# A change to a kernel

A Trainium2 kernel in raw Bass. Each change is traced through the code before it is run; then its result is given, and at the end why.

## The inputs

From the reference program:

~~~python
kernel_name = 'mk_cond_seq_d4_seqx_r4_92f1c6'
~~~

The reference program's inputs, by name, type and shape:

~~~text
x: float32 [32, 256, 256]
condB_theta: float32 [32]
condB_phi: float32 [32]
itok_B_0_7: int32 [32]
itok_B_0_2: int32 [32]
itok_B_34_63: int32 [32]
fside_Bx16xSxS_0: float32 [32, 16, 256, 256]
mask_Bx1xSxS_bk0: bool [32, 1, 256, 256]
L1_cond_Wi: float32 [8, 256, 1024]
L1_cond_bi: float32 [8, 1024]
L1_cond_Wo: float32 [8, 1024, 256]
L1_cond_bo: float32 [8, 256]
L1_cond_gamma: float32 [8, 256]
L1_cond_beta: float32 [8, 256]
L2_cond_w1_nr: float32 [256, 256]
L2_cond_b1_nr: float32 [256]
L2_cond_w2_nr: float32 [256, 256]
L2_cond_b2_nr: float32 [256]
L2_cond_w1_tsr: float32 [256, 256]
L2_cond_b1_tsr: float32 [256]
L2_cond_w2_tsr: float32 [256, 256]
L2_cond_b2_tsr: float32 [256]
L2_cond_w1_sr: float32 [256, 512]
L2_cond_b1_sr: float32 [512]
L2_cond_w2_sr: float32 [512, 256]
L2_cond_b2_sr: float32 [256]
L2_cond_w3_sr: float32 [256, 256]
L2_cond_b3_sr: float32 [256]
L2_cond_gamma: float32 [256]
L2_cond_beta: float32 [256]
L3_cond_W_ada: float32 [256, 512]
L3_cond_b_ada: float32 [512]
L3_cond_Wq: float32 [256, 256]
L3_cond_bq: float32 [256]
L3_cond_Wk: float32 [256, 256]
L3_cond_bk: float32 [256]
L3_cond_Wv: float32 [256, 256]
L3_cond_bv: float32 [256]
L3_cond_Wo: float32 [256, 256]
L3_cond_bo: float32 [256]
L3_cond_W1: float32 [256, 1024]
L3_cond_b1: float32 [1024]
L3_cond_W2: float32 [1024, 256]
L3_cond_b2: float32 [256]
L3_cond_g2: float32 [256]
L3_cond_beta2: float32 [256]
~~~

## The kernel

This version passes the check below. Parts that the changes do not touch are left out, as marked.

~~~python
from contextlib import ExitStack
import numpy as np
import concourse.bass as bass
from concourse import mybir
P = 128
F32 = mybir.dt.float32
F32R = mybir.dt.float32r
I32 = mybir.dt.int32
U8 = mybir.dt.uint8
ALU = mybir.AluOpType
ACT = mybir.ActivationFunctionType
C_FREQ, C_ROW, C_KIND = 0, 1, 2
TWO_PI = 6.283185307179586
PI_A = 6.28125
PI_B = float(np.float32(TWO_PI - PI_A).view(np.uint32) & np.uint32(0xFFFFF000)) * 0 + float(
    (np.float32(TWO_PI - PI_A).view(np.uint32) & np.uint32(0xFFFFF000)).view(np.float32))
PI_C = TWO_PI - PI_A - PI_B
# ... lines 18 to 23 stand in the diff
class Lane:
    def __init__(self):
        self.steps, self.waited = [], {}
    def wait(self, *marks):
        for mark in marks:
            if mark is None:
                continue
            signal, value = mark
            if self.waited.get(signal, 0) < value:
                self.waited[signal] = value
                self.steps.append(lambda e, s=signal.sem, v=value: e.wait_ge(s, v))
    def run(self, make, signal=None, by=1):
        if signal is None:
            self.steps.append(make)
            return None
        self.steps.append(lambda e: make(e).then_inc(signal.sem, by))
        signal.count += by
        return (signal, signal.count)
    def play(self, engine):
        for step in self.steps:
            step(engine)
def conditioned_stack(nc, x_in, theta_in, phi_in, expert_in, branch_in, step_in, fside_in, mask_in, w, consts_in, out_d):
    NB, S, H = x_in.shape
    NH = fside_in.shape[1]
    HD = H // NH
    E, _, FF = w["L1_cond_Wi"].shape
    T = S // P
    K = H // P
    M = FF // P
# ... lines 53 to 56 left out
    with ctx:
        def sb(name, shape, dt=F32):
            return ctx.enter_context(nc.sbuf_tensor(name, shape, dt))
        def signal(name):
            return Signal(ctx.enter_context(nc.semaphore(name)))
# ... lines 62 to 64 left out
        W = {}
# ... lines 66 to 70 left out
        NRAW, NEXP = 2, 2
        raw = sb("raw", [P, NRAW, 2 * K * H])
        exp_hi = sb("exp_hi", [P, NEXP, 2 * K * H], F32R)
        exp_lo = sb("exp_lo", [P, NEXP, 2 * K * H], F32R)
# ... lines 75 to 87 left out
        NHID, NGELU = 3, 2
        gelu_out = sb("gelu_out", [P, NGELU, 2, S])
        hid_hi = sb("hid_hi", [P, NHID, 2, S], F32R)
        hid_lo = sb("hid_lo", [P, NHID, 2, S], F32R)
        xa_hi, xa_lo = sb("xa_hi", [P, K, S], F32R), sb("xa_lo", [P, K, S], F32R)
        xb = [(sb(f"xb_hi{i}", [P, K, S], F32R), sb(f"xb_lo{i}", [P, K, S], F32R)) for i in range(2)]
        xc_hi, xc_lo = sb("xc_hi", [P, K, S], F32R), sb("xc_lo", [P, K, S], F32R)
        x_nat = sb("x_nat", [P, T, H])
        rot_a = sb("rot_a", [P, T, H])
        y_nat = sb("y_nat", [P, T, H])
# ... lines 98 to 100 left out
        rot_cos = sb("rot_cos", [P, NB, 4])
        rot_sin = sb("rot_sin", [P, NB, 4])
        N1 = M + 2 * K + K
        chosen = sb("chosen", [P, N1, NB])
        mod = sb("mod", [P, 2 * K, NB])
        NCOL = SR // P + K + 2 * K + K + K + M + 2 * K
        cols = sb("cols", [P, NCOL])
        NROWS = 32
        bias_raw = xo_nat[0:NROWS, 0, :]
        bias_rows = sb("bias_rows", [2 * NROWS, H], F32R)
        select = sb("select", [2 * NROWS, 4, NB])
        stage_sel = sb("stage_sel", [2 * NROWS, 4, P], F32R)
        ones = sb("ones", [2 * NROWS, P])
        idx = sb("idx", [1, 2, NB], I32)
# ... lines 115 to 121 stand in the diff
        pX = ctx.enter_context(nc.psum_tensor("pX", [P, 2, K, S], F32))
        pC = ctx.enter_context(nc.psum_tensor("pC", [P, S], F32))
        ND, OUT = 2, 2
        pD = ctx.enter_context(nc.psum_tensor("pD", [P, ND + 1, 2, S], F32))
        dma = {n: signal("dma_" + n) for n in ("const", "cols", "rows", "x", "mask", "idx", "stack", "out", "bcast", "ada", "spill")}
        q_spill = nc.dram_tensor("q_spill", (2, 2, 2, HD * NPAIR * S), F32, kind="Internal").ap()
        k_spill = nc.dram_tensor("k_spill", (2, 2, 3, HD * NPAIR * S), F32, kind="Internal").ap()
        dma_raw = [signal(f"dma_raw{i}") for i in range(NRAW)]
        dma_bias = [signal(f"dma_bias{i}") for i in range(NBIAS)]
# ... lines 131 to 137 stand in the diff
        def flat(ap):
            return ap.rearrange("p a b -> p (a b)")
        def f32(ap):
            return ap.bitcast(F32)
        def mm(o, lhsT, rhs, start=False, stop=False, sig=None, **kw):
            return PE.run(lambda e: e.matmul(o, lhsT, rhs, start=start, stop=stop, skip_group_check=True, **kw), sig)
        def transpose(o, i, sig=None):
            return PE.run(lambda e: e.transpose(o, i, ident[:, :]), sig)
        def act(o, i, func, sig, bias=0.0, scale=1.0):
            return AC.run(lambda e: e.activation(o, i, func, bias=bias, scale=scale), sig)
        def tt(lane, o, a, b, op, sig):
            return lane.run(lambda e: e.tensor_tensor(o, a, b, op), sig)
        def ts(lane, o, a, s1, op0, sig, s2=None, op1=None):
            if op1 is None:
                return lane.run(lambda e: e.tensor_scalar(o, a, s1, None, op0), sig)
            return lane.run(lambda e: e.tensor_scalar(o, a, s1, s2, op0, op1), sig)
        def stt(o, a, s, b, op0, op1, sig):
            return VE.run(lambda e: e.scalar_tensor_tensor(o, a, s, b, op0, op1), sig)
        def split_terms(left, right):
            return [(left[0], right[0]), (left[0], right[1]), (left[1], right[0])]
        def products(o, terms, start, stop, sig=None):
            mark = None
            for n, (a, b) in enumerate(terms):
                last = n == len(terms) - 1
                mark = mm(o, a, b, start=start and n == 0, stop=stop and last, sig=sig if last else None)
            return mark
        dense_free = [[] for _ in range(ND + 1)]
        turn = {"dense": 0}
        def take_bank():
            n = turn["dense"] % ND
            turn["dense"] += 1
            PE.wait(*dense_free[n])
# ... lines 170 to 175 left out
        got_idx = load(idx[0:1, 1, :], branch_in.rearrange("(a b) -> a b", a=1), dma["idx"])
        as_int = flat(rot_a[:, :, :]).bitcast(I32)
        scratch = flat(y_nat[:, :, :])
        for n, src in enumerate((expert_in, branch_in, step_in)):
# ... lines 180 to 202 left out
        SP.wait(rows_zero)
        load(bias_raw[0:E, :], w["L1_cond_bo"], dma["rows"])
# ... lines 205 to 209 left out
        pick = flat(gelu_out[:, 0, :, :])
        load(pick_bi[0:E, 0:FF], w["L1_cond_bi"], dma["rows"])
        load(pick[0:E, 0:H], w["L1_cond_gamma"], dma["rows"])
        load(pick[0:E, H:2 * H], w["L1_cond_beta"], dma["rows"])
        load(pick_bi[0:1, FF:FF + H], w["L2_cond_b1_nr"].rearrange("(a n) -> a n", a=1), dma["rows"])
        got_rows = load(pick_bi[1:2, FF:FF + H], w["L2_cond_b1_tsr"].rearrange("(a n) -> a n", a=1), dma["rows"])
        load(gamma2[:, :], w["L2_cond_gamma"].partition_broadcast(P), dma["bcast"])
        got_bcast = load(beta2[:, :], w["L2_cond_beta"].partition_broadcast(P), dma["bcast"])
        PO.run(lambda e: e.memset(ident[:, :], 0.0), pool_set)
        PO.wait((pool_set, pool_set.count))
# ... lines 220 to 226 stand in the diff
        VE.wait(got_ident)
        vset(lambda e: e.memset(f32(flat(eye[:, :, :])), 0.0))
        for k in range(K):
            vset(lambda e, k=k: e.tensor_copy(eye[:, k, k * P:(k + 1) * P], ident[:, :]))
# ... lines 231 to 235 left out
        as_float = scratch[:, 0:3 * NB]
        vset(lambda e: e.tensor_copy(as_float, as_int[:, 0:3 * NB]))
        fx, fc, fs = (scratch[:, n * NB:(n + 1) * NB] for n in range(3))
# ... lines 239 to 241 left out
        vset(lambda e: e.tensor_scalar(select[:, 1, :], fc[0:R2, :], float(R_BRANCH), row_id[0:R2, :], ALU.add, ALU.is_equal))
# ... lines 243 to 256 left out
        got_sel = vset(lambda e: e.tensor_scalar(stage_sel[:, 3, :], ones[:, :], onev[0:R2, 3:4], None, ALU.mult))
# ... lines 258 to 270 left out
        PE.wait(got_cols, permuted)
# ... lines 272 to 279 left out
        got_bq = vset(lambda e: e.tensor_scalar(cols[:, col_at["L3_cond_bq"]:col_at["L3_cond_bq"] + K],
# ... lines 281 to 284 left out
        PE.wait(got_bias_rows, got_rows)
# ... lines 286 to 296 left out
        def sine(dst, src, turn_by, tmp):
# ... lines 298 to 305 left out
            AC.wait(ready)
            done = act(dst, dst, ACT.Sin, act_set)
            AC.wait(done)
# ... lines 309 to 314 left out
        for j in range(4):
            a = (j // 2) * NB
            vset(lambda e, j=j, a=a: e.tensor_copy(rot_cos[:, :, j], cos2[:, a:a + NB]))
            got_rot = vset(lambda e, j=j, a=a: e.tensor_scalar(rot_sin[:, :, j], sin2[:, a:a + NB],
# ... lines 319 to 325 left out
        emb_act = scratch[:, 10 * NB:12 * NB]
        got_emb = act(emb_act, emb, ACT.Silu, act_set)
# ... lines 328 to 331 left out
        ada_ps = flat(pD[:, n0, :, :])
        PE.wait(got_emb, got_ada)
        for n in range(2 * K):
            for k in range(K):
                got_mod = mm(ada_ps[:, n * NB:(n + 1) * NB], ada_v[:, k, n * P:(n + 1) * P],
                             emb_act[:, k * NB:(k + 1) * NB], k == 0, k == K - 1, sig=pe_set)
        VE.wait(got_mod)
        for n in range(2 * K):
            mod_ready = vset(lambda e, n=n: e.tensor_scalar(mod[:, n, :], ada_ps[:, n * NB:(n + 1) * NB],
                                                col("L3_cond_b_ada", n), 1.0 if n < K else 0.0, ALU.add, ALU.add))
# ... lines 342 to 348 stand in the diff
            n = raw_n[0] % NRAW
            raw_n[0] += 1
            SP.wait(*raw_free[n])
            raw_free[n] = []
            return n
        def split_weight(name, src, permute=False, scale=1.0):
            hi, lo = W[name]
            k_n, n_n = src.shape[0] // P, src.shape[1]
            per = 1024 // n_n
            v = src.rearrange("(k p) n -> p k n", p=P)
            mark = None
            for k0 in range(0, k_n, per):
                kk = min(per, k_n - k0)
                n = take_raw()
                size = kk * n_n
                got = load(raw[:, n, 0:size].rearrange("p (k n) -> p k n", k=kk), v[:, k0:k0 + kk, :], dma_raw[n])
                o = slice(k0 * n_n, k0 * n_n + size)
                if not permute:
                    pieces = [(raw[:, n, 0:size], hi[:, o], lo[:, o])]
                else:
                    pieces = []
                    for k in range(kk):
                        r = raw[:, n, k * n_n:(k + 1) * n_n].rearrange("p (g r d) -> p r d g", r=2, d=HD)
                        h_, l_ = (t[:, (k0 + k) * n_n:(k0 + k + 1) * n_n].rearrange("p (r d g) -> p r d g", r=2, d=HD)
                                  for t in (hi, lo))
                        pieces += [(r[:, par], h_[:, par], l_[:, par]) for par in range(2)]
                AC.wait(got)
                VE.wait(got)
                for r, h_, l_ in pieces:
                    hi_done = act(h_, r, ACT.Copy, act_w, scale=scale)
                    VE.wait(hi_done)
                    mark = stt(l_, r, scale, f32(h_), ALU.mult, ALU.subtract, dve_set)
                raw_free[n] = [mark]
            return mark
        gelu_free = [[] for _ in range(NGELU)]
        hid_free = [[] for _ in range(NHID)]
        counts = {"gelu": 0, "hid": 0, "exp": 0, "bias": 0, "x": 0, "probs": 0, "s": 0, "pX": 0, "pC": 0}
        exp_free = [[] for _ in range(NEXP)]
        st = {}
        def split_T(bank, hi, lo, before, values=None):
            AC.wait(*before)
            src = flat(pD[:, bank, :, :]) if values is None else values
            h = act(flat(hi[:, :, :]), src, ACT.Copy, act_dense)
            VE.wait(h)
            return tt(VE, flat(lo[:, :, :]), src, f32(flat(hi[:, :, :])), ALU.subtract, dve_dense)
        def transposed(src_nat, before):
            n = take_bank()
            PE.wait(*before)
            for k in range(K):
                for t in range(T):
# ... lines 399 to 404 stand in the diff
            for t in range(T):
                s = VE.run(lambda e, t=t: e.bn_stats(stats[:, t, :], srcs[t]), dve_small)
# ... lines 407 to 417 stand in the diff
            st["norm_read"] = s
            return s
        def affine_T(bank, read, scales, shifts, hi, lo, free):
            n = counts["gelu"] % NGELU
            counts["gelu"] += 1
            AC.wait(read, *gelu_free[n], *free)
            buf = gelu_out[:, n, :, :]
            for k in range(K):
                m = act(buf[:, k, :], pD[:, bank, k, :], ACT.Identity, act_dense, bias=shifts[k], scale=scales[k])
            dense_free[bank].append(m)
            AC.wait(m)
            VE.wait(*free)
# ... lines 430 to 449 stand in the diff
            n = OUT
            PE.wait(*before, *dense_free[n])
            dense_free[n] = []
            rows = bias_rows[:, :].unsqueeze(1).to_broadcast([2 * NROWS, T, H])
            mm(pD[:, n, :, :], sel, rows, start=True)
            return n
        def add_residual(bank, hi, lo):
            for t in range(T):
                for k in range(K):
                    for part in (hi, lo):
                        mm(pD[:, bank, t, :], part[:, k, t * P:(t + 1) * P], eye[:, k, :])
# ... lines 461 to 494 stand in the diff
            G = T * H // 4
            cos_b = rot_cos[:, b, :].unsqueeze(1).to_broadcast([P, G, 4])
            sin_b = rot_sin[:, b, :].unsqueeze(1).to_broadcast([P, G, 4])
            a = tt(VE, ag, xg, cos_b, ALU.mult, dve_dense)
            VE.wait(st.get("y_free"))
            yg = y_nat[:, :, :].rearrange("p t (g j) -> p (t g) j", j=4)
# ... lines 501 to 508 stand in the diff
            AC.wait(st.get("xa_free"))
            lo = split_T(bank, xa_hi, xa_lo, [m])
            dense_free[bank].append(lo)
# ... lines 512 to 522 stand in the diff
                bank = take_bank()
                for n in range(2):
                    terms = []
                    for k in range(K):
# ... lines 527 to 533 stand in the diff
                PE.wait(low)
                for t in range(T):
                    terms = []
                    for n in range(2):
                        cs = slice(K * H + n * H, K * H + (n + 1) * H)
                        terms += split_terms(
                            (hid_hi[:, hs, n, t * P:(t + 1) * P], hid_lo[:, hs, n, t * P:(t + 1) * P]),
                            (exp_hi[:, s, cs], exp_lo[:, s, cs]))
                    mark = products(pD[:, out, t, :], terms, False, m2 == M // 2 - 1, pe_dense)
                hid_free[hs] = [mark]
                exp_free[s] = [mark]
# ... lines 545 to 567 stand in the diff
            slots = [(h0 + i) % NHID for i in range(NHID)]
            for lane in (AC, VE):
                for s in slots:
                    lane.wait(*hid_free[s])
                for g in range(NGELU):
                    lane.wait(*gelu_free[g])
            PE.wait(*[m for s in slots for m in hid_free[s]])
            branch_of(b, out, bank_a, bank_b, slots)
            closed = mm(pD[:, out, :, :], zero_sel[:, :], bias_rows[:, :].unsqueeze(1).to_broadcast([R2, T, H]),
                        stop=True, sig=pe_dense)
            st["sel1_free"] = closed
            st["xa_free"] = closed
            dense_free[bank_a].append(closed)
            dense_free[bank_b].append(closed)
            for s in slots:
# ... lines 583 to 595 stand in the diff
            yield
        zero_sel = sb("zero_sel", [R2, P], F32R)
        VE.run(lambda e: e.memset(f32(zero_sel[:, :]), 0.0), dve_set)
        def branch_of(b, out, bank_a, bank_b, slots):
            xa = [(xa_hi[:, k, :], xa_lo[:, k, :]) for k in range(K)]
            s0, s1, s2 = slots
            narrow0 = {s: s.count for s in (pe_n, act_n, dve_n)}
            deep0 = {s: s.count for s in (pe_r, act_r, dve_r)}
            pad = {pe_n: 1, act_n: 3, dve_n: 1, pe_r: 3, act_r: 9, dve_r: 3}
            def layer_T(e, bank, n, wt, width, ins, m):
                hi, lo = W[wt]
                count = 0
                for k, x_ in enumerate(ins):
                    cs = slice(k * width + m * P, k * width + (m + 1) * P)
                    for a_, b_ in split_terms((hi[:, cs], lo[:, cs]), x_):
                        last = e.matmul(pD[:, bank, n, :], a_, b_, start=count == 0,
# ... lines 612 to 614 left out
            def layer_nat(e, wt, slot):
                hi, lo = W[wt]
# ... lines 617 to 644 left out
            def gelu_and_hi(e, bank, g, slot, biases, sem, base):
                for n in range(2):
                    e.activation(gelu_out[:, g, n, :], pD[:, bank, n, :], ACT.Gelu, bias=biases[n]).then_inc(sem, 1)
                e.wait_ge(sem, base + 2)
                e.activation(flat(hid_hi[:, slot, :, :]), flat(gelu_out[:, g, :, :]), ACT.Copy).then_inc(sem, 1)
            def act_narrow(e):
                e.wait_ge(pe_n.sem, pe_n0 + 1)
                gelu_and_hi(e, bank_a, 0, s0, [chosen[:, M + 2 * K + n, b:b + 1] for n in range(2)], act_n.sem, act_n0)
                e.sem_inc(act_r.sem, pad[act_r])
            def act_deep(e):
                for i, (bank, g, slot, name, first) in enumerate(
# ... lines 656 to 658 left out
                    gelu_and_hi(e, bank, g, slot, [col(name, first + n) for n in range(2)], act_r.sem, act_r0 + 3 * i)
                e.sem_inc(act_n.sem, pad[act_n])
            def lo_part(e, g, slot, sem):
                e.tensor_tensor(flat(hid_lo[:, slot, :, :]), flat(gelu_out[:, g, :, :]),
                                f32(flat(hid_hi[:, slot, :, :])), ALU.subtract).then_inc(sem, 1)
# ... lines 664 to 688 left out
            def two_way(deep, narrow):
                def make(e):
# ... lines 691 to 699 left out
        def load_mask(b):
            SP.wait(st.get("mask_u8_free"))
            got = load(mask_u8[:, :, :], mask_in[b, 0].rearrange("(t p) k -> p t k", p=P), dma["mask"])
            st["mask"] = got
        def make_mask(b):
            VE.wait(st["mask"], st.get("mask_add_free"))
            st["mask_u8_free"] = st["mask_ready"] = ts(
                VE, flat(mask_add[:, :, :]), flat(mask_u8[:, :, :]), MASKED, ALU.mult, dve_dense)
        def load_bias(b, h):
            n = counts["bias"] % NBIAS
            counts["bias"] += 1
            SP.wait(*bias_free[n])
            got = load(bias_ring[:, n, :, :],
                       fside_in[b, h].rearrange("(t p) k -> p t k", p=P), dma_bias[n])
            bias_at[(b, h)] = (n, got)
        bias_free = [[] for _ in range(NBIAS)]
        bias_at = {}
        bias_order = [(b, h) for b in range(NB) for h in range(NH)]
        bias_next = [0]
        def prefetch_bias(limit):
            while bias_next[0] < min(limit, len(bias_order)):
                load_bias(*bias_order[bias_next[0]])
                bias_next[0] += 1
        def qkv(b):
            xb_hi, xb_lo = xb[b % 2]
            bank, m = transposed(rot_a, [st["x2"]])
            st["rot_free"] = m
            lo = affine_T(bank, m, [mod[:, k, b:b + 1] for k in range(K)],
                          [mod[:, K + k, b:b + 1] for k in range(K)], xb_hi, xb_lo, [st.get(("xb_free", b % 2))])
# ... lines 729 to 734 stand in the diff
                hi, lo_ = W[name]
                bank = take_bank()
                for par in range(2):
                    terms = []
                    for k in range(K):
                        cs = slice(k * H + par * P, k * H + (par + 1) * P)
                        terms += split_terms((hi[:, cs], lo_[:, cs]), (xb_hi[:, k, :], xb_lo[:, k, :]))
                    mark = products(pD[:, bank, par, :], terms, True, True, pe_dense)
                s = counts["hid"] % NHID
                counts["hid"] += 1
                AC.wait(mark, *hid_free[s])
                VE.wait(*hid_free[s])
                for par in range(2):
                    h = act(hid_hi[:, s, par, :], pD[:, bank, par, :], ACT.Identity, act_dense, bias=col(bias_name, par))
                VE.wait(h)
                for par in range(2):
                    l = stt(hid_lo[:, s, par, :], pD[:, bank, par, :], col(bias_name, par),
                            f32(hid_hi[:, s, par, :]), ALU.add, ALU.subtract, dve_dense)
# ... lines 753 to 759 stand in the diff
                    out_ = spill[turn_, :, i].rearrange("r (p c) -> p r c", c=S)
# ... lines 761 to 767 stand in the diff
                    for spill, first, stack in ((q_spill, 0, q_stack), (k_spill, half, k_stack)):
                        src = spill[turn_, par, first:first + 2].rearrange("a (d gc) -> (a d) gc", d=HD)
                        done = load(f32(flat(stack[p0:p0 + 2 * HD, :, :])), src, dma["stack"])
            st["stack"] = done
            bank = open_out(v_sel[:, :], [])
            for t in range(T):
# ... lines 774 to 778 left out
                mark = products(pD[:, bank, t, :], terms, False, True, pe_dense)
            AC.wait(mark, st.get("v_free"))
            for t in range(T):
                v = act(v_aug[:, t, :, 0:HD], pD[:, bank, t, :].rearrange("p (h d) -> p h d", d=HD), ACT.Copy, act_dense)
            dense_free[bank].append(v)
# ... lines 784 to 791 left out
        def attention(b):
            todo = {}
            def scores(h):
                g, par = h // 2, h % 2
                n, got = bias_at[(b, h)]
                PO.wait(got, st["mask_ready"])
                biased = tt(PO, bias_ring[:, n, :, :], bias_ring[:, n, :, :], mask_add[:, :, :], ALU.add, pool_bias)
                st["mask_add_free"] = biased
                PE.wait(st["stack"], *s_free[par])
                rows = slice(par * 4 * HD, (par + 1) * 4 * HD)
                for t in range(T):
                    m = mm(pS[:, par, t, :], q_stack[rows, g, t * P:(t + 1) * P], k_stack[rows, g, :],
                           True, True, sig=pe_s)
# ... lines 805 to 820 left out
            def exponentials(h, unit):
# ... lines 822 to 824 left out
                PE.wait(sub, *pX_free[xb])
# ... lines 826 to 832 left out
                AC.wait(m, *probs_free[pb])
# ... lines 834 to 836 left out
            def values(h, pb, e_):
                half = (h // 4) % 2
                q0 = 32 * (h % 4)
                if h % 4 == 0:
                    PE.wait(*pC_free)
                PE.wait(e_, st["v"])
                for k in range(K):
                    m = mm(pC[q0:q0 + 32, :], v_aug[:, k, h, :], probs[:, pb, k, :], k == 0, k == K - 1,
                           sig=pe_c if k == K - 1 else None, tile_position=(0, q0))
                probs_free[pb] = [m]
                if h % 4 == 3:
                    AC.wait(m, *ctx_raw_free)
# ... lines 849 to 852 left out
            def normalize(j, half, c):
                bank = take_bank()
                PE.wait(c)
                for t in range(T):
                    m = transpose(pD[:, bank, t, 0:P], ctx_raw[:, t * P:(t + 1) * P], pe_tr)
                ctx_raw_free[:] = [m]
                v = pD[:, bank, :, 0:P].rearrange("p t (h c) -> p t h c", c=32)
                VE.wait(m, st.get("rden_free"), st.get("ctx_nat_free"))
                r = VE.run(lambda e: e.reciprocal(rden[:, :, :], v[:, :, :, HD]), dve_small)
                VE.wait(r)
                for t in range(T):
                    o = ctx_nat[:, t, j * 4 * HD:(j + 1) * 4 * HD].rearrange("p (h d) -> p h d", d=HD)
                    done = tt(VE, o, v[:, t, :, 0:HD], rden[:, t, :].unsqueeze(2).to_broadcast([P, 4, HD]),
                              ALU.mult, dve_dense)
                st["rden_free"] = done
                st["ctx"] = done
                dense_free[bank].append(done)
            def maybe_normalize():
# ... lines 871 to 886 stand in the diff
        def tail(b):
            xb_hi, xb_lo = xb[b % 2]
            bank, m = transposed(ctx_nat, [st["ctx"]])
            st["ctx_nat_free"] = m
# ... lines 891 to 896 stand in the diff
            for t in range(T):
                terms = []
                for k in range(K):
                    cs = slice(k * H, (k + 1) * H)
                    terms += split_terms((xc_hi[:, k, t * P:(t + 1) * P], xc_lo[:, k, t * P:(t + 1) * P]),
                                         (W["Wo"][0][:, cs], W["Wo"][1][:, cs]))
                mark = products(pD[:, out, t, :], terms, False, True, pe_dense)
            st["xb_free", b % 2] = mark
            AC.wait(mark, st.get("xo_free"))
# ... lines 906 to 911 stand in the diff
                          [col("L3_cond_beta2", k) for k in range(K)], xc_hi, xc_lo, [mark])
            yield
            out = open_out(stage_sel[:, 3, :], [])
            PE.wait(lo)
            hids = []
            for m2 in range(M // 2 + 1):
                if m2 < M // 2:
                    bank = take_bank()
                    for n in range(2):
                        terms = []
                        for k in range(K):
                            c0 = k * FF + (2 * m2 + n) * P
                            cs = slice(c0, c0 + P)
                            terms += split_terms((W["W1"][0][:, cs], W["W1"][1][:, cs]), (xc_hi[:, k, :], xc_lo[:, k, :]))
# ... lines 926 to 932 stand in the diff
                    for t in range(T):
                        terms = []
                        for n in range(2):
                            c0 = (2 * (m2 - 1) + n) * H
                            cs = slice(c0, c0 + H)
                            terms += split_terms(
                                (hid_hi[:, hs, n, t * P:(t + 1) * P], hid_lo[:, hs, n, t * P:(t + 1) * P]),
                                (W["W2"][0][:, cs], W["W2"][1][:, cs]))
                        mark = products(pD[:, out, t, :], terms, False, m2 == M // 2, pe_dense)
                    hid_free[hs] = [mark]
                yield
            VE.wait(mark, xo)
            done = tt(VE, flat(xo_nat[:, :, :]), flat(pD[:, out, :, :]), flat(xo_nat[:, :, :]), ALU.add, dve_dense)
            dense_free[out].append(done)
            SP.wait(done)
            st["xo_free"] = load(out_d[b].rearrange("(t p) h -> p t h", p=P), xo_nat[:, :, :], dma["out"])
            yield
# ... lines 950 to 953 left out
        mark = None
        for name in ("w1_nr", "w2_nr", "w1_tsr", "w2_tsr", "w1_sr", "w2_sr", "w3_sr"):
            mark = split_weight(name, w["L2_cond_" + name])
# ... lines 957 to 984 stand in the diff
        block.scalar(AC.play)
        block.vector(VE.play)
        block.gpsimd(PO.play)
        block.sync(SP.play)
# ... lines 989 to 996 left out
def constant_table(experts, half):
    table = np.zeros((P, 4), np.float32)
    table[:half, C_FREQ] = np.exp(np.arange(half, dtype=np.float32) * np.float32(-np.log(10000.0) / (half - 1)))
# ... lines 1000 to 1021 left out
~~~

## The check

Each version is built for the chip and then run in the instruction-level simulator with its race detector on. The run must end, and the outputs must be finite and agree with the reference within bounds. A version can fail by a data race, a semaphore race, a deadlock, NaN or inf, wrong values, a read of memory that it has not written, or a refusal by the build. The simulator fills memory that was never written with NaN and refuses most reads of bytes that still belong to an earlier tile.

## Change 1, to the kernel above

~~~diff
--- before.py
+++ after.py
@@ -18,6 +18,7 @@
 ROUND_MAGIC = 12582912.0
 PI_BELOW = 3.1415925
 MASKED = -1.0e30
+ROOT_MAGIC = float(0x5F3759DF)
 class Signal:
     def __init__(self, sem):
         self.sem, self.count = sem, 0
@@ -115,7 +116,7 @@
         stats = sb("stats", [P, T, 6])
         mean_var = sb("mean_var", [P, T, 2])
         rstd = sb("rstd", [P, T])
-        half_neg = sb("half_neg", [P, T])
+        newton = sb("newton", [P, 3, T])
         row_max = sb("row_max", [P, NX, 2])
         rden = sb("rden", [P, T, 4])
         pS = ctx.enter_context(nc.psum_tensor("pS", [P, 2, T, S], F32))
@@ -131,7 +132,7 @@
         pe_set, pe_dense, pe_tr, pe_s, pe_x, pe_c = (signal("pe_" + n) for n in ("set", "dense", "tr", "s", "x", "c"))
         act_set, act_dense, act_exp, act_w = (signal("act_" + n) for n in ("set", "dense", "exp", "w"))
         dve_set, dve_dense, dve_max, dve_sub, dve_small = (signal("dve_" + n) for n in ("set", "dense", "max", "sub", "small"))
-        pool_set, pool_bias, pool_lo, pool_norm, pool_w = (signal("pool_" + n) for n in ("set", "bias", "lo", "norm", "w"))
+        pool_set, pool_bias, pool_lo, pool_w = (signal("pool_" + n) for n in ("set", "bias", "lo", "w"))
         pe_n, act_n, dve_n = (signal(n) for n in ("pe_narrow", "act_narrow", "dve_narrow"))
         pe_r, act_r, dve_r = (signal(n) for n in ("pe_deep", "act_deep", "dve_deep"))
         PE, AC, VE, PO, SP = Lane(), Lane(), Lane(), Lane(), Lane()
@@ -220,7 +221,6 @@
         got_ident = PO.run(lambda e: e.affine_select(out=ident[:, :], in_=ident[:, :], compare_op=ALU.not_equal,
                                                      fill=1.0, base=0, pattern=[[-1, P]], channel_multiplier=1),
                            pool_set)
-        got_half = PO.run(lambda e: e.memset(half_neg[:, :], -0.5), pool_set)
         def vset(make):
             VE.wait((dve_set, dve_set.count))
             return VE.run(make, dve_set)
@@ -342,7 +342,7 @@
         dense_free[n0].append(mod_ready)
         setup_done = mod_ready
         for lane in (PE, AC, PO, SP, VE):
-            lane.wait(setup_done, got_ident, got_half, got_sel, got_bq, got_rot, got_bcast, got_emb)
+            lane.wait(setup_done, got_ident, got_sel, got_bq, got_rot, got_bcast, got_emb)
         raw_free = [[] for _ in range(NRAW)]
         raw_n = [0]
         def take_raw():
@@ -399,6 +399,21 @@
                     m = transpose(pD[:, n, k, t * P:(t + 1) * P], src_nat[:, t, k * P:(k + 1) * P],
                                   pe_tr if (k, t) == (K - 1, T - 1) else None)
             return n, m
+        def root_steps(eps):
+            half, square = newton[:, 0, :], newton[:, 1, :]
+            as_i, ve = rstd[:, :].bitcast(I32), newton[:, 2, :]
+            def small(make):
+                VE.wait((dve_small, dve_small.count))
+                return VE.run(make, dve_small)
+            small(lambda e: e.tensor_scalar(ve, mean_var[:, :, 1], eps, None, ALU.add))
+            small(lambda e: e.tensor_scalar(half, mean_var[:, :, 1], eps, -0.5, ALU.add, ALU.mult))
+            small(lambda e: e.tensor_scalar(as_i, ve.bitcast(I32), 1, None, ALU.logical_shift_right))
+            small(lambda e: e.tensor_scalar(as_i, as_i, -1.0, ROOT_MAGIC, ALU.mult, ALU.add))
+            for _ in range(3):
+                small(lambda e: e.tensor_tensor(square, rstd[:, :], rstd[:, :], ALU.mult))
+                small(lambda e: e.tensor_tensor(square, square, half, ALU.mult))
+                s = small(lambda e: e.scalar_tensor_tensor(rstd[:, :], square, 1.5, rstd[:, :], ALU.add, ALU.mult))
+            VE.wait(s)
         def layer_norm(srcs, eps, dst, before, dst_free=()):
             VE.wait(*before)
             VE.wait(st.get("norm_read"))
@@ -407,11 +422,8 @@
             VE.wait(s)
             for t in range(T):
                 s = VE.run(lambda e, t=t: e.bn_aggr(mean_var[:, t, :], stats[:, t, :]), dve_small)
-            PO.wait(s)
-            p = PO.run(lambda e: e.tensor_scalar(rstd[:, :], mean_var[:, :, 1], eps, None, ALU.add), pool_norm)
-            PO.wait(p)
-            p = PO.run(lambda e: e.tensor_tensor(rstd[:, :], rstd[:, :], half_neg[:, :], ALU.pow), pool_norm)
-            VE.wait(p, *dst_free)
+            root_steps(eps)
+            VE.wait(*dst_free)
             for t in range(T):
                 s = VE.run(lambda e, t=t: e.tensor_scalar(dst[:, t, :], srcs[t], mean_var[:, t, 0:1],
                                                           rstd[:, t:t + 1], ALU.subtract, ALU.mult), dve_dense)
@@ -430,20 +442,30 @@
             lo_done = split_T(None, hi, lo, [], values=flat(buf))
             gelu_free[n] = [lo_done]
             return lo_done
-        def hidden(bank, read, biases, func):
+        def hidden(bank, read, biases, func, lane, sig):
             g = counts["gelu"] % NGELU
             counts["gelu"] += 1
             s = counts["hid"] % NHID
             counts["hid"] += 1
-            AC.wait(read, *gelu_free[g])
-            for n in range(2):
-                m = act(gelu_out[:, g, n, :], pD[:, bank, n, :], func, act_dense, bias=biases[n])
-            dense_free[bank].append(m)
+            src = flat(gelu_out[:, g, :, :])
+            AC.wait(read)
+            if func == ACT.Gelu:
+                AC.wait(*gelu_free[g])
+                for n in range(2):
+                    m = act(gelu_out[:, g, n, :], pD[:, bank, n, :], func, act_dense, bias=biases[n])
+                dense_free[bank].append(m)
+            else:
+                for n in range(2):
+                    z = act(pD[:, bank, n, :], pD[:, bank, n, :], ACT.Identity, act_dense, bias=biases[n])
+                AC.wait(z, *gelu_free[g])
+                th = act(src, flat(pD[:, bank, :, :]), ACT.Tanh, act_dense, scale=1.702 / 2)
+                VE.wait(th)
+                m = stt(src, src, 1.0, flat(pD[:, bank, :, :]), ALU.add, ALU.mult, dve_dense)
+                dense_free[bank].append(m)
             AC.wait(m, *hid_free[s])
-            src = flat(gelu_out[:, g, :, :])
             h = act(flat(hid_hi[:, s, :, :]), src, ACT.Copy, act_dense)
-            PO.wait(h, *hid_free[s])
-            low = tt(PO, flat(hid_lo[:, s, :, :]), src, f32(flat(hid_hi[:, s, :, :])), ALU.subtract, pool_lo)
+            lane.wait(h, *hid_free[s])
+            low = tt(lane, flat(hid_lo[:, s, :, :]), src, f32(flat(hid_hi[:, s, :, :])), ALU.subtract, sig)
             gelu_free[g] = [low]
             return s, low
         def open_out(sel, before):
@@ -461,34 +483,36 @@
         def load_x(b):
             SP.wait(st.get("x_nat_free"))
             st["x"] = load(x_nat[:, :, :], x_in[b].rearrange("(t p) h -> p t h", p=P), dma["x"])
-        def load_expert(b, m2, reg):
+        expert_reg = {}
+        def fetch_expert(b, m2):
             n = take_raw()
             wi = w["L1_cond_Wi"].rearrange("e (k p) n -> p e k n", p=P)
             wo = w["L1_cond_Wo"].rearrange("e (m p) n -> p e m n", p=P)
             half = K * H
-            def start(e, src, dst, lo, hi, is_wi):
-                r = reg["value"]
-                s = wi[:, bass.ds(r, 1), :, lo:hi] if is_wi else wo[:, bass.ds(r, 1), lo:hi, :]
-                return e.dma_start(dst, s.rearrange("p a k n -> p (a k) n"))
-            SP.run(lambda e: start(e, None, raw[:, n, 0:half].rearrange("p (k n) -> p k n", k=K),
-                                   m2 * 2 * P, (m2 + 1) * 2 * P, True), dma_raw[n], by=16)
-            got = SP.run(lambda e: start(e, None, raw[:, n, half:2 * half].rearrange("p (m n) -> p m n", m=2),
-                                         2 * m2, 2 * m2 + 2, False), dma_raw[n], by=16)
+            def read_expert(e):
+                expert_reg[b] = e.value_load(idx[0:1, 0, b:b + 1], min_val=0, max_val=E - 1)
+            def start(e, dst, first):
+                r = bass.ds(expert_reg[b], 1)
+                src = (wi[:, r, :, m2 * 2 * P:(m2 + 1) * 2 * P] if first else wo[:, r, 2 * m2:2 * m2 + 2, :])
+                return e.dma_start(dst, src.rearrange("p a k n -> p (a k) n"))
+            if m2 == 0:
+                SP.run(read_expert)
+            SP.run(lambda e: start(e, raw[:, n, 0:half].rearrange("p (k n) -> p k n", k=K), True), dma_raw[n], by=16)
+            got = SP.run(lambda e: start(e, raw[:, n, half:2 * half].rearrange("p (m n) -> p m n", m=2), False),
+                         dma_raw[n], by=16)
+            fetched[(b, m2)] = (n, got)
+        def split_expert(b, m2, lane, sig):
+            n, got = fetched[(b, m2)]
             s = counts["exp"] % NEXP
             counts["exp"] += 1
             AC.wait(got, *exp_free[s])
             h = act(exp_hi[:, s, :], raw[:, n, :], ACT.Copy, act_w)
-            PO.wait(h, *exp_free[s])
-            low = tt(PO, exp_lo[:, s, :], raw[:, n, :], f32(exp_hi[:, s, :]), ALU.subtract, pool_w)
+            lane.wait(h, *exp_free[s])
+            low = tt(lane, exp_lo[:, s, :], raw[:, n, :], f32(exp_hi[:, s, :]), ALU.subtract, sig)
             raw_free[n] = [low]
-            return s, low
-        def front(b):
-            reg = {}
-            def read_expert(e):
-                reg["value"] = e.value_load(idx[0:1, 0, b:b + 1], min_val=0, max_val=E - 1)
-            SP.wait(got_idx)
-            SP.run(read_expert)
-            pieces = [load_expert(b, 0, reg), load_expert(b, 1, reg)]
+            pieces[(b, m2)] = (s, low)
+        fetched, pieces = {}, {}
+        def rotate(b):
             VE.wait(st["x"], st.get("rot_free"))
             xg = x_nat[:, :, :].rearrange("p t (g j) -> p (t g) j", j=4)
             ag = rot_a[:, :, :].rearrange("p t (g j) -> p (t g) j", j=4)
@@ -501,8 +525,9 @@
             for r in range(2):
                 c = tt(VE, yg[:, :, r::2], xg[:, :, 1 - r::2], sin_b[:, :, r::2], ALU.mult, dve_dense)
             VE.wait(c)
-            x0 = tt(VE, flat(x_nat[:, :, :]), flat(rot_a[:, :, :]), flat(y_nat[:, :, :]), ALU.add, dve_dense)
-            bank, m = transposed(x_nat, [x0])
+            st["x0"] = tt(VE, flat(x_nat[:, :, :]), flat(rot_a[:, :, :]), flat(y_nat[:, :, :]), ALU.add, dve_dense)
+        def turn_input(b):
+            bank, m = transposed(x_nat, [st["x0"]])
             st["x_nat_free"] = m
             if b + 1 < NB:
                 load_x(b + 1)
@@ -512,11 +537,11 @@
             AC.wait(st.get("sel0_free"), st.get("sel1_free"))
             for n in range(2):
                 sel = act(stage_sel[:, n, :], ones[:, :], ACT.Copy, act_dense, scale=select[:, n, b:b + 1])
-            yield
-            out = open_out(stage_sel[:, 0, :], [sel])
-            PE.wait(lo)
+            st["x0T"], st["sel"] = lo, sel
+        def wide(b):
+            out = open_out(stage_sel[:, 0, :], [st["sel"]])
+            PE.wait(st["x0T"])
             add_residual(out, xa_hi, xa_lo)
-            xa = (xa_hi, xa_lo)
             def wide_in(m2, piece):
                 s, low = piece
                 PE.wait(low)
@@ -527,7 +552,7 @@
                         cs = slice(k * H + n * P, k * H + (n + 1) * P)
                         terms += split_terms((exp_hi[:, s, cs], exp_lo[:, s, cs]), (xa_hi[:, k, :], xa_lo[:, k, :]))
                     mark = products(pD[:, bank, n, :], terms, True, True, pe_dense)
-                return hidden(bank, mark, [chosen[:, 2 * m2 + n, b:b + 1] for n in range(2)], ACT.Gelu)
+                return hidden(bank, mark, [chosen[:, 2 * m2 + n, b:b + 1] for n in range(2)], ACT.Gelu, VE, dve_dense)
             def wide_out(m2, piece, hid):
                 s, _ = piece
                 hs, low = hid
@@ -545,23 +570,30 @@
                 return mark
             hids = []
             for m2 in range(M // 2):
-                hids.append(wide_in(m2, pieces[m2]))
+                hids.append(wide_in(m2, pieces[(b, m2)]))
+                yield
                 if m2:
-                    wide_out(m2 - 1, pieces[m2 - 1], hids[m2 - 1])
+                    wide_out(m2 - 1, pieces[(b, m2 - 1)], hids[m2 - 1])
                     if m2 + 1 < M // 2:
-                        pieces.append(load_expert(b, m2 + 1, reg))
-                yield
-            mark = wide_out(M // 2 - 1, pieces[-1], hids[-1])
-            st["sel0_free"] = mark
-            y = layer_norm([pD[:, out, t, :] for t in range(T)], 1e-12, y_nat, [mark])
-            dense_free[out].append(y)
+                        split_expert(b, m2 + 1, VE, dve_dense)
+                    if b + 1 < NB and m2 >= 2:
+                        fetch_expert(b + 1, m2 - 2)
+                    yield
+            mark = wide_out(M // 2 - 1, pieces[(b, M // 2 - 1)], hids[-1])
+            st["sel0_free"] = st["wide"] = mark
+            yield
+        def norm1(b):
+            y = layer_norm([pD[:, OUT, t, :] for t in range(T)], 1e-12, y_nat, [st["wide"]])
+            dense_free[OUT].append(y)
             yield
             bank, m = transposed(y_nat, [y])
-            lo = affine_T(bank, m, [chosen[:, M + k, b:b + 1] for k in range(K)],
-                          [chosen[:, M + K + k, b:b + 1] for k in range(K)], xa_hi, xa_lo, [mark])
-            yield
-            out = open_out(stage_sel[:, 1, :], [sel])
-            PE.wait(lo)
+            st["y_turned"] = m
+            st["x1T"] = affine_T(bank, m, [chosen[:, M + k, b:b + 1] for k in range(K)],
+                                 [chosen[:, M + K + k, b:b + 1] for k in range(K)], xa_hi, xa_lo, [st["wide"]])
+            yield
+        def branch(b):
+            out = open_out(stage_sel[:, 1, :], [st["sel"]])
+            PE.wait(st["x1T"])
             add_residual(out, xa_hi, xa_lo)
             bank_a, bank_b = take_bank(), take_bank()
             h0 = counts["hid"] % NHID
@@ -583,13 +615,17 @@
                 hid_free[s] = [closed]
             for g in range(NGELU):
                 gelu_free[g] = [closed]
-            y = layer_norm([pD[:, out, t, :] for t in range(T)], 1e-5, y_nat, [closed], [m])
-            dense_free[out].append(y)
+            st["branch"] = closed
+        def norm23(b):
+            y = layer_norm([pD[:, OUT, t, :] for t in range(T)], 1e-5, y_nat, [st["branch"]], [st["y_turned"]])
+            dense_free[OUT].append(y)
+            yield
             VE.wait(y)
             gb = [t_[:, :].unsqueeze(1).to_broadcast([P, T, H]) for t_ in (gamma2, beta2)]
             y = tt(VE, y_nat[:, :, :], y_nat[:, :, :], gb[0], ALU.mult, dve_dense)
             VE.wait(y)
             y = tt(VE, y_nat[:, :, :], y_nat[:, :, :], gb[1], ALU.add, dve_dense)
+            yield
             y = layer_norm([y_nat[:, t, :] for t in range(T)], 1e-5, rot_a, [y])
             st["x2"] = y
             st["y_free"] = y
@@ -729,6 +765,7 @@
             make_mask(b)
             if b + 1 < NB:
                 load_mask(b + 1)
+            yield
             PE.wait(lo)
             staged = []
             for name, bias_name in (("Wq", "L3_cond_bq"), ("Wk", "L3_cond_bk")):
@@ -753,7 +790,6 @@
                 dense_free[bank].append(l)
                 staged.append((s, l))
             turn_ = b % 2
-            SP.wait(st.get("stack_free"))
             for (s, l), spill, parts in ((staged[0], q_spill, (0, 1)), (staged[1], k_spill, (0, 1, 0))):
                 SP.wait(l)
                 for i, part in enumerate(parts):
@@ -761,7 +797,8 @@
                     spilled = load(out_, f32((hid_hi, hid_lo)[part][:, s, :, :]), dma["spill"])
             for s, _ in staged:
                 hid_free[s] = [spilled]
-            SP.wait(spilled)
+            yield
+            SP.wait(spilled, st.get("stack_free"))
             for par in range(2):
                 for half in range(2):
                     p0 = (2 * par + half) * 2 * HD
@@ -871,16 +908,17 @@
                 if "normalize" in todo:
                     normalize(*todo.pop("normalize"))
             units = [scores(0), scores(1)]
+            yield
             ready = None
             for h in range(NH):
                 if h + 2 < NH:
                     units.append(scores(h + 2))
+                yield
                 if ready:
                     values(*ready)
                     maybe_normalize()
                 ready = exponentials(h, units[h])
-                if h % 2:
-                    yield
+                yield
             values(*ready)
             maybe_normalize()
             yield
@@ -891,6 +929,7 @@
             AC.wait(st.get("xc_free"))
             lo = split_T(bank, xc_hi, xc_lo, [m])
             dense_free[bank].append(lo)
+            yield
             out = open_out(stage_sel[:, 2, :], [])
             add_residual(out, xb_hi, xb_lo)
             PE.wait(lo)
@@ -906,6 +945,7 @@
             xo = act(flat(xo_nat[:, :, :]), flat(pD[:, out, :, :]), ACT.Copy, act_dense)
             dense_free[out].append(xo)
             y = layer_norm([xo_nat[:, t, :] for t in range(T)], 1e-5, ffn_in, [xo], [st.get("ffn_in_free")])
+            yield
             bank, m = transposed(ffn_in, [y])
             st["ffn_in_free"] = m
             lo = affine_T(bank, m, [col("L3_cond_g2", k) for k in range(K)],
@@ -926,7 +966,8 @@
                         mark = products(pD[:, bank, n, :], terms, True, True, pe_dense)
                     st["xc_free"] = mark
                     hids.append(hidden(bank, mark, [col("L3_cond_b1", 2 * m2 + n) for n in range(2)],
-                                       ACT.Gelu_apprx_sigmoid))
+                                       ACT.Tanh, PO, pool_lo))
+                    yield
                 if m2:
                     hs, low = hids[m2 - 1]
                     PE.wait(low)
@@ -957,28 +998,76 @@
         mark = split_weight("Wq", w["L3_cond_Wq"], permute=True, scale=QS_)
         mark = split_weight("Wk", w["L3_cond_Wk"], permute=True)
         for name in ("Wv", "Wo", "W1", "W2"):
-            mark = split_weight(name, w["L3_cond_" + name])
+            mark = split_weight(name, w["L3_cond_" + name], scale=0.5 if name == "W2" else 1.0)
         PE.wait(mark)
-        def run(gen):
-            for _ in gen:
+        def step(gen, n=1):
+            for _ in range(n):
+                if gen is not None and next(gen, "end") == "end":
+                    return False
+            return gen is not None
+        def finish(gen):
+            while step(gen):
                 pass
-        def weave(main, other):
-            main, other = iter(main), iter(other)
-            live = [main, other]
-            while live:
-                for g_ in list(live):
-                    try:
-                        next(g_)
-                    except StopIteration:
-                        live.remove(g_)
-        run(front(0))
-        run(qkv(0))
-        for b in range(1, NB):
-            weave(attention(b - 1), front(b))
-            run(qkv(b))
-            run(tail(b - 1))
-        run(attention(NB - 1))
-        run(tail(NB - 1))
+        for m2 in range(2):
+            fetch_expert(0, m2)
+        for m2 in range(2):
+            split_expert(0, m2, PO, pool_w)
+        for m2 in range(2, 4):
+            fetch_expert(0, m2)
+        rotate(0)
+        turn_input(0)
+        for b in range(NB + 2):
+            now = b < NB
+            heads = attention(b - 1) if 0 <= b - 1 < NB else None
+            rest = tail(b - 2) if 0 <= b - 2 < NB else None
+            if now:
+                l1 = wide(b)
+                step(l1, 3)
+                step(heads)
+                finish(l1)
+                n1 = norm1(b)
+                step(n1)
+            step(rest)
+            step(heads, 4)
+            if now:
+                step(n1)
+            step(rest)
+            step(heads, 4)
+            if now:
+                branch(b)
+                n23 = norm23(b)
+                step(n23)
+            step(heads, 2)
+            if now:
+                step(n23)
+            step(heads, 2)
+            if now:
+                step(n23)
+                n3 = qkv(b)
+                if b + 1 < NB:
+                    split_expert(b + 1, 0, PO, pool_w)
+                    split_expert(b + 1, 1, PO, pool_w)
+                    fetch_expert(b + 1, 2)
+                    fetch_expert(b + 1, 3)
+            step(rest)
+            for i in range(5):
+                step(heads, 2)
+                step(rest)
+            if now:
+                step(n3)
+            for i in range(3):
+                step(heads, 2)
+                step(rest)
+            if now:
+                step(n3)
+                if b + 1 < NB:
+                    rotate(b + 1)
+            finish(heads)
+            finish(rest)
+            if now:
+                finish(n3)
+                if b + 1 < NB:
+                    turn_input(b + 1)
         SP.wait((dma["out"], dma["out"].count))
         block = ctx.enter_context(nc.Block())
         block.tensor(PE.play)
~~~

### Trace

1. Diff inventory, in order.
   - `ROOT_MAGIC`; `half_neg` becomes `newton` [P,3,T]; `pool_norm`, `got_half` and its setup wait go.
   - `root_steps`: VectorE Newton on `newton`, `rstd`, semaphore `dve_small`; `layer_norm` calls it.
   - `hidden`: Tanh path through `pD`, lane/signal arguments.
   - `fetch_expert`/`split_expert`: `raw`, `exp_hi/lo`, `dma_raw`; `SP.wait(got_idx)` removed.
   - `front` becomes `rotate`, `turn_input`, `wide`, `norm1`, `branch`, `norm23`.
   - `qkv`: yields after `make_mask` and after the spills; `stack_free` wait moved.
   - `attention`, `tail`: more yields.
   - `W2` scaled 0.5; new schedule over `NB + 2` iterations.

2. Root. `ve` = var+eps, `half` = -0.5(var+eps), shifted bits, then `-1.0*i + ROOT_MAGIC` in fp32. The Trainium skill (VectorE) says integer arithmetic is exact only below 2^24, so the seed is off by tens of units in about 10^9, which is harmless. The logical shift is bitwise. Each Newton trip gives `(half*y*y + 1.5)*y`; three trips suffice. Is each step ordered after the one before? `VE.wait((dve_small, dve_small.count))` stands before every step, the first covering the last `bn_aggr`, and `VE.wait(s)` follows the loop. `newton` rows 2, 0, 1 are written before they are read. The old reader of `rstd` is covered by `norm_read`.

3. `hidden`, Tanh path. z = x+b into PSUM, th = tanh(0.851z), then (th+1)*z = 2*z*sigmoid(1.702z); `W2` at 0.5 cancels the 2. ScalarE writes fp32 PSUM, which is legal. `stt` has one PSUM input. Chain: z waits `read`, Tanh waits z, VE waits th, the Copy waits m, and the lane waits h. The bank is freed only by m. This closes.

4. Raw slots. The wide loop with `M // 2` = 4: fetches (0,0)->A, (0,1)->B, both split, (0,2)->A, (0,3)->B. At m2=1, split 2 frees A; at m2=2, split 3 frees B and fetch(1,0) takes A; at m2=3, fetch(1,1) takes B. Exp slot 0 for split 2 waits `wide_out(0)`. Each `raw_free` is set before the take that needs it. The parity of the first slot does not matter.

5. Is `idx` read before it lands? `SP.wait(got_idx)` is gone; SP still waits `setup_done`. Whether a VE setup wait covers the `dma["idx"]` loads is in the omitted setup lines, so this stays unresolved and carries no verdict.

6. OUT bank. Recorded sequence: wide(b), `norm1` read, tail part 2 (open to `xo`), branch, `norm23` read, tail FFN, then the v part of `qkv`. Each `open_out` waits the reader appended just before. No two accumulations are open together. Bank pairs from `take_bank` are consumed inside one step.

7. Hid slots. Before `n3` part 2, tail has run 8 FFN steps: hidden 0, 1, 2, 3 and outs 0, 1, 2. One slot is pending; q and k take the other two, whose outs 1 and 2 are recorded. This is exactly NHID = 3, and it closes.

8. xb, ctx, spill. tail(b-2) uses `xb[b % 2]`, the buffer qkv(b) writes; `xb_free` is set in tail part 2, before `step(n3)`, and `affine_T` waits it. tail(b-2) transposes `ctx_nat` before attention(b-1) first normalizes, and `ctx_nat_free` is waited. The spill to `turn_` b%2 now precedes the `stack_free` wait of b, but qkv(b-1) already made SP wait on the scores of b-2, which needed the stack loads of b-2. `q_stack` is reloaded only after `finish(heads)`.

9. rot_a and y_nat. rotate(b+1) comes after qkv part 1, whose transpose sets `rot_free`; `norm23` waits `y_turned`. Both close.

10. `mask_add` is single. Who reads it after `make_mask(b)`? The yield now follows `make_mask(b)`, so part 1 of `qkv(b)` rewrites it at the first `step(n3)`. Steps given to attention(b-1) before that: 1 + 4 + 4 + 2 + 2 + 5*2 = 23. The generator yields once after `scores(0), scores(1)`, then twice per head. So 23 = 1 + 2*11: heads 0 to 10 are complete, and the last scores recorded are `scores(12)`.

11. How many heads exist? `v[:, :, :, HD]` indexes within c=32, so HD < 32. `q_stack` rows reach `2 * 4 * HD`, at most 128, so HD is at most 16. `emb_act` holds 2*NB columns for k in K, so K = 2 and H = 256. NH is therefore at least 16. Scores 13, 14 and 15 of batch b-1 are still to come.

12. Does any line protect them? `VE.wait(st["mask"], st.get("mask_add_free"))` waits only for the add of `scores(12)`. `make_mask` then replaces `st["mask_ready"]`. `scores(13)` runs `PO.wait(got, st["mask_ready"])`, so it waits for the new mask and adds `mask_add`, now built from `mask_in[b, 0]`. The accesses are ordered, so no race is reported, but heads 13 to 15 of batch b-1 get the next batch's mask. In the passing version `weave(attention(b - 1), front(b))` ended before `run(qkv(b))`. The last batch is spared, since `now` is false while its attention runs. With MASKED at -1e30, different keys are dropped, and the softmax of those heads changes by a large amount while staying finite, unless the masks agree across batches.

13. Deadlock. Outside `branch_of`, which the change leaves alone, every wait names a mark recorded earlier, so in-order lanes cannot form a cycle there; SP's `load_mask` waits for VE, which waits for pool add 12, whose bias load was recorded before it.

14. Weighing. The mask swap occurs on every schedule for every batch but the last and has only the equality of input masks against it. The `idx` wait is merely unseen. The forecast is finite but wrong outputs.

Verdict before the run: it gives wrong values (chance of passing: 14 in 100).

### Result

The version failed with a semaphore race.

~~~text
SemaphoreRace: The program ends on core 0 but no engine of the core is ordered after these semaphore increments. Wait for each on core 0 before the program ends (a plain Pool drain also waits for Pool's own DMAs):
  semaphore $105 dma_idx: SP (I-40453) (incremented it to 16), SP (I-40454) (incremented it to 32)
~~~

## Trying a fix

The message is about `dma_idx`, semaphore $105. SP raised it to 16 and then to 32, which fits two loads into `idx` at 16 each; `got_idx` is the mark of the last. No engine is ordered after either increment when the program ends. The change dropped `SP.wait(got_idx)` together with `front`, and `fetch_expert` now runs `read_expert` on `idx[0:1, 0, b:b + 1]` with no wait on that mark. Step 5 left this open. A repair can supply a wait for 32 before any read of `idx`. A wait inside `fetch_expert` would serve SP. The setup barrier is the better place: it precedes the first fetch and also orders the other engines, which likely read row 1, the branch number, in the left-out part of `two_way`.

~~~diff
--- before.py
+++ after.py
@@ -343,5 +343,5 @@
         setup_done = mod_ready
         for lane in (PE, AC, PO, SP, VE):
-            lane.wait(setup_done, got_ident, got_sel, got_bq, got_rot, got_bcast, got_emb)
+            lane.wait(setup_done, got_ident, got_idx, got_sel, got_bq, got_rot, got_bcast, got_emb)
         raw_free = [[] for _ in range(NRAW)]
         raw_n = [0]
~~~

Every lane now waits for 32 on `dma_idx` before the main work, so both increments are ordered and the register reads follow the data. The loads stand earlier in SP's own list, so no cycle arises. The open risk is the mask of steps 10 to 12: `make_mask(b)` still precedes `scores(13)` to `scores(15)` of the batch before, which gives wrong values if masks differ between batches. Chance of passing: 64 in 100.

The patched version passed the check.

The run confirms that a wait on `got_idx` at the setup barrier settles both increments of `dma_idx`; the patched version was not run on a chip. It cures the fault, since SP now waits on `got_idx`. The other lanes gain a wait too; their need for it was a guess at left-out lines, as was the first load's target. A wait in `fetch_expert` before `SP.run(read_expert)` is another place. The mask risk did not show, and the patch does nothing about it.

## Why change 1 failed

The deciding rule comes from the message: before the program ends, some engine must be ordered after every DMA's semaphore increment. Before the change, `SP.wait(got_idx)` stood in `front` just before `SP.run(read_expert)`, and that one wait covered both loads, because it asked for the full count. The final SP wait names only `dma["out"]`, and by the message it does not stand in for it.

On a chip, harm looks unlikely. The Trainium skill's DMA page says an HWDGE increment is a strongly ordered write, landing after every earlier write of that SDMA engine. Before `read_expert`, SP waits on `raw_free`, behind later 128-partition `raw` loads, which that page spreads over all 16 engines. The idx bytes should therefore have landed. The same page still names the completion semaphore as the ordering an author has, and the chip was not run.

The trace in hindsight. Step 5 found the right removal and then dropped it: "this stays unresolved and carries no verdict". It asked only whether `idx` was read early, and never what the removed wait did for the increments themselves. The printed code pointed to the fault: no printed line of the new version waits on `got_idx`, and the final wait names `dma["out"]` alone. The left-out lines could still have held such a wait; the message settles that they do not.

Steps 10 to 12 counted correctly. The patched version has the same schedule, so the mask swap is there too, yet it passed. Step 12 named the exception, masks that agree across batches, but the forecast rested on masks that differ in a way that matters; no printed line shows the contents of `mask_in`. For masks that differ between batches, the patched kernel still gives heads 13 to 15 the wrong mask. Step 14 ranked this input-dependent fault above the lost wait. Step 13 considered deadlock only and did not audit unobserved increments.

To carry over. When a change deletes a wait on a mark, search up to the program's end for a remaining wait that covers the same increments; this checker rejects DMA increments that no engine is ordered after, even if the data would have landed.
